# A change to a kernel

A Trainium2 kernel in Tile for eight cores. Each change is traced through the code before it is run; then its result is given, and at the end why.

## The inputs

From the reference program:

~~~python
kernel_name = 'mk_adj_preln_d2_adj_64_8a1050'
~~~

The reference program's inputs, by name, type and shape, before any split over the cores:

~~~text
x: bfloat16 [4096, 64]
adj: bfloat16 [4096, 4096]
L0_gnn_weight: bfloat16 [64, 64]
L0_gnn_bias: bfloat16 [64]
L1_gnn_weight: bfloat16 [64, 64]
L1_gnn_bias: bfloat16 [64]
~~~

## The kernel

This version passes the check below.

~~~python
import numpy as np
import ml_dtypes
from contextlib import ExitStack
from concourse import mybir
import concourse.bass as bass
F32 = mybir.dt.float32
BF = mybir.dt.bfloat16
F32R = mybir.dt.float32r
I16 = mybir.dt.int16
AF = mybir.ActivationFunctionType
ALU = mybir.AluOpType
AX = mybir.AxisListType
N = 4096
NB = 32
OWN = 4
C = 64
KF = 70
KU = 66
LN_EPS = 1e-5
CREG = 2.0 ** -10
BIG = 1e10
VMAX = float(2.0 * np.arctanh(np.float64(np.float32(1.0 - 1e-5))))
TINY = 6e-8
GRP = [list(range(8))]
QOFF = {3: 0, 2: 4096, 1: 7168, 0: 9216}
NF = 10240
SLOTS = [(3, 4, 4), (3, 0, 4), (2, 4, 4), (2, 0, 4), (1, 0, 8), (0, 0, 8)]
def input_shard_spec():
    eight = ("core_a", "core_b", "hbm")
    return {"adj": (eight, None), "x": (eight, None)}
def _consts():
    ident = np.eye(128, dtype=np.float32)
    tri = 12800.0 * ident - 128.0 * np.tril(np.ones((128, 128), np.float32), -1)
    cw = np.zeros((128, 32), np.float32)
    for b in range(NB):
        for k in range(16):
            cw[k, b] = -128.0 if 2 * k > b else 0.0
            cw[32 + k, b] = -128.0 if 2 * k + 1 > b else 0.0
    sel = np.zeros((128, 2), np.float32)
    sel[64, 0] = sel[96, 0] = 1.0
    sel[64:66, 1] = 1.0
    a = np.concatenate([ident, tri, cw, sel], axis=1)
    return a.astype(ml_dtypes.bfloat16)
class _Pinned:
    def __init__(self, tc, eng):
        self._tc, self._eng = tc, eng
    def __getattr__(self, name):
        f = getattr(self._eng, name)
        def call(*a, **k):
            return self._tc.keep_in_program_order(f(*a, **k))
        return call
def kernel(tc, ins, outs):
    nc = tc.nc
    out = outs[0]
    x, adj = ins["x"], ins["adj"]
    cst = _consts()
    cdram = nc.inline_tensor(cst, name="cst")
    V, S, P, T = (_Pinned(tc, e) for e in (nc.vector, nc.scalar, nc.gpsimd, nc.tensor))
    with ExitStack() as es:
        pool = es.enter_context(tc.sbuf_pool(name="main", bufs=1))
        sm = es.enter_context(tc.sbuf_pool(name="small", bufs=1))
        wk = es.enter_context(tc.sbuf_pool(name="work", bufs=3))
        psE = es.enter_context(tc.psum_pool(name="psE", bufs=2))
        psC = es.enter_context(tc.psum_pool(name="psC", bufs=2))
        psA = es.enter_context(tc.psum_pool(name="psA", bufs=1))
        xo = pool.tile([128, OWN, C], BF, name="xo")
        nc.sync.dma_start(out=xo[:], in_=x[:, :].rearrange("(k p) c -> p k c", p=128))
        aT = pool.tile([128, NB, 512], BF, name="aT")
        def load_at(c):
            nc.sync.dma_start_transpose(out=aT[:, c * 8:(c + 1) * 8, :], in_=adj[:, c * 1024:(c + 1) * 1024])
        load_at(3)
        cb = pool.tile([128, cst.shape[1]], BF, name="cb")
        nc.scalar.dma_start(out=cb[:], in_=cdram[:, :])
        S.preload_act_table_set("abs_reciprocal_sqrt_and_small")
        w0b = pool.tile([128, C], BF, name="w0b")
        w1b = pool.tile([128, C], BF, name="w1b")
        for q in range(2):
            nc.sync.dma_start(out=w0b[64 * q:64 * q + 64, :], in_=ins["L0_gnn_weight"][:, :])
            nc.sync.dma_start(out=w1b[64 * q:64 * q + 64, :], in_=ins["L1_gnn_weight"][:, :])
        bb = pool.tile([128, 2, C], BF, name="bb")
        nc.sync.dma_start(out=bb[:, 0, :], in_=ins["L0_gnn_bias"][:].unsqueeze(0).to_broadcast([128, C]))
        nc.sync.dma_start(out=bb[:, 1, :], in_=ins["L1_gnn_bias"][:].unsqueeze(0).to_broadcast([128, C]))
        ident, tri = cb[:, 0:128], cb[:, 128:256]
        cw, sel = cb[:, 256:288], cb[:, 288:290]
        epst = pool.tile([128, 1], F32, name="epst")
        P.memset(epst[:], LN_EPS)
        XN = pool.tile([128, OWN, KF], F32, name="XN")
        YN = pool.tile([128, OWN, KF], F32, name="YN")
        P.memset(XN[:, :, 67:68], 1.0)
        P.memset(YN[:, :, 67:68], 0.5)
        zk = pool.tile([128, KU], BF, name="zk")
        P.memset(zk[:], 0.0)
        ones32 = pool.tile([128, 32], BF, name="ones32")
        P.memset(ones32[:], 1.0)
        ind = pool.tile([128, 16, 32], BF, name="ind")
        P.memset(ind[:], 0.0)
        P.memset(ind[:].rearrange("p k r -> p (k r)")[:, 0:512:33], 1.0)
        m2 = pool.tile([128, 2], F32R, name="m2")
        P.memset(m2[:].bitcast(F32), -2.0)
        identf = pool.tile([128, 128], F32, name="identf")
        P.tensor_copy(identf[:], ident)
        tdbs = pool.tile([128, 4, 512], BF, name="tdbs")
        P.memset(tdbs[64:128, :, :], 0.0)
        XF = pool.tile([128, 512], F32R, name="XF")
        YF = pool.tile([128, 2, 8, 256], F32R, name="YF")
        XA = pool.tile([128, 512], F32R, name="XA")
        P.memset(XA[64:128, :].bitcast(F32), 0.0)
        P.memset(XF[64:128, :].bitcast(F32), 0.0)
        V.memset(YF[64:128, 0, :, :].bitcast(F32), 0.0)
        P.memset(YF[64:128, 1, :, :].bitcast(F32), 0.0)
        R = pool.tile([128, NF], BF, name="R")
        RA = pool.tile([128, NF], BF, name="RA")
        SS = pool.tile([128, NF], BF, name="SS")
        mw = pool.tile([128, NB, 512], BF, name="mw")
        td = psA.tile([128, 512], F32, name="td")
        dgt = psA.tile([128, 512], F32, name="ag")
        tds = pool.tile([128, 512], F32, name="tds")
        def stats(Xc, nb, tg):
            st = sm.tile([128, nb, 6], F32, name="st" + tg)
            mv = sm.tile([128, nb, 2], F32, name="mv" + tg)
            for k in range(nb):
                V.bn_stats(st[:, k, :], Xc[:, k, :])
            for k in range(nb):
                V.bn_aggr(mv[:, k, :], st[:, k, :])
            return mv
        def mask(c):
            V.tensor_scalar(out=mw[:, c * 8:(c + 1) * 8, :], in0=aT[:, c * 8:(c + 1) * 8, :], scalar1=0.0, scalar2=None, op0=ALU.not_equal)
        def totals(c):
            if c < 3:
                T.matmul(td[0:32, :], ident[:, 0:32], tdbs[:, c + 1, :], start=True, stop=False, tile_position=(0, 0))
                T.matmul(td[32:64, :], ident[:, 32:64], tdbs[:, c + 1, :], start=True, stop=False, tile_position=(0, 32))
            for k in range(4 * c, 4 * c + 4):
                f, l = k == 12, k == 4 * c + 3
                T.matmul(td[0:32, :], ind[:, k, :], mw[:, 2 * k, :], start=f, stop=l, tile_position=(0, 0))
                T.matmul(td[32:64, :], ind[:, k, :], mw[:, 2 * k + 1, :], start=f, stop=l, tile_position=(0, 32))
                l = k == 3
                T.matmul(dgt[64:96, :], ones32[:], aT[:, 2 * k, :], start=f, stop=l, tile_position=(0, 64))
                T.matmul(dgt[96:128, :], ones32[:], aT[:, 2 * k + 1, :], start=f, stop=l, tile_position=(0, 96))
        cts = {}
        def relu_mm(b):
            cts[b] = psC.tile([128, 512], F32, name="ct")
            T.matmul(cts[b][:], tri, mw[:, b, :], start=True, stop=False)
            T.matmul(cts[b][:], cw[:, b:b + 1].to_broadcast([128, 128]), tdbs[:, b // 8, :], start=False, stop=True)
        def relu(b, eng):
            o = mw[:, b, :].bitcast(I16)
            if eng is S:
                S.activation(o, cts[b][:], AF.Relu)
            else:
                V.tensor_scalar(out=o, in0=cts[b][:], scalar1=0.0, scalar2=None, op0=ALU.max)
        mv = stats(xo, OWN, "o")
        ro = sm.tile([128, OWN], F32, name="ro")
        S.activation(ro[:], mv[:, :, 1], AF.Abs_reciprocal_sqrt, bias=epst[:])
        zo = sm.tile([128, OWN, C], F32, name="zo")
        ho = pool.tile([128, OWN, C], BF, name="ho")
        sq = sm.tile([128, OWN, C], F32, name="sq")
        x2o = pool.tile([128, OWN], F32, name="x2o")
        for k in range(OWN):
            V.tensor_scalar(out=zo[:, k, :], in0=xo[:, k, :], scalar1=mv[:, k, 0:1], scalar2=ro[:, k:k + 1],
                            op0=ALU.subtract, op1=ALU.mult)
        for k in range(OWN):
            V.tensor_scalar(out=ho[:, k, :], in0=zo[:, k, :], scalar1=0.0, scalar2=None, op0=ALU.max)
            if k % 2 == 0:
                S.activation(sq[:, k, :], ho[:, k, :], AF.Square, accum_out=x2o[:, k:k + 1])
        for k in (1, 3):
            V.scalar_tensor_tensor(out=sq[:, k, :], in0=ho[:, k, :], scalar=1.0, in1=ho[:, k, :], op0=ALU.mult, op1=ALU.mult,
                                   accum_out=x2o[:, k:k + 1])
        omx = pool.tile([128, OWN], F32, name="omx")
        V.tensor_scalar(out=omx[:], in0=x2o[:], scalar1=-1.0, scalar2=1.0, op0=ALU.mult, op1=ALU.add)
        ax = sm.tile([128, OWN], F32, name="ax")
        V.tensor_scalar(out=ax[:], in0=x2o[:], scalar1=1.0 + CREG, scalar2=1e-9, op0=ALU.mult, op1=ALU.add)
        dd = sm.tile([128, OWN], F32, name="dd")
        V.tensor_scalar(out=dd[:], in0=omx[:], scalar1=0.0, scalar2=TINY, op0=ALU.is_equal, op1=ALU.mult)
        V.tensor_tensor(out=dd[:], in0=dd[:], in1=omx[:], op=ALU.add)
        alo = pool.tile([128, OWN], F32, name="alo")
        V.reciprocal(out=alo[:], in_=dd[:])
        V.tensor_scalar(out=YN[:, :, 68], in0=dd[:], scalar1=0.0, scalar2=None, op0=ALU.is_gt)
        V.tensor_scalar(out=YN[:, :, 69], in0=dd[:], scalar1=0.0, scalar2=None, op0=ALU.is_lt)
        V.tensor_tensor(out=YN[:, :, 0:64], in0=ho[:], in1=alo[:].unsqueeze(2).to_broadcast([128, OWN, C]), op=ALU.mult)
        V.tensor_copy(YN[:, :, 64:66], alo[:].unsqueeze(2).to_broadcast([128, OWN, 2]))
        V.tensor_tensor(out=YN[:, :, 66], in0=alo[:], in1=x2o[:], op=ALU.mult)
        V.tensor_scalar(out=XN[:, :, 0:64], in0=YN[:, :, 0:64], scalar1=-2.0, scalar2=None, op0=ALU.mult)
        V.tensor_tensor(out=ax[:], in0=ax[:], in1=alo[:], op=ALU.mult)
        V.tensor_scalar(out=XN[:, :, 66], in0=alo[:], scalar1=1.0 + CREG, scalar2=None, op0=ALU.mult)
        axh = sm.tile([128, OWN], BF, name="axh")
        V.tensor_copy(axh[:], ax[:])
        V.tensor_scalar(out=XN[:, :, 68], in0=YN[:, :, 69], scalar1=BIG, scalar2=None, op0=ALU.mult)
        V.tensor_scalar(out=XN[:, :, 69], in0=YN[:, :, 68], scalar1=BIG, scalar2=None, op0=ALU.mult)
        V.tensor_copy(XN[:, :, 64], axh[:])
        V.tensor_tensor(out=XN[:, :, 65], in0=ax[:], in1=axh[:], op=ALU.subtract)
        yown = pool.tile([KF, 512], F32R, name="yown")
        yps = psE.tile([128, 2, 512], F32, name="e")
        for q in (1, 0):
            for k in (2 * q, 2 * q + 1):
                T.transpose(yps[0:KF, q, (k % 2) * 128:(k % 2 + 1) * 128], YN[:, k, :], identf[:])
            S.activation(yown[:, 256 * q:256 * q + 256], yps[0:KF, q, 0:256], AF.Copy)
        P.tensor_copy(YF[0:1, 0, 0, 0:1], aT[0:1, 31, 0:1])
        xps = psE.tile([128, 2, 512], F32, name="e")
        for k in range(OWN):
            T.transpose(xps[0:KF, 0, k * 128:(k + 1) * 128], XN[:, k, :], identf[:])
        S.activation(XA[0:68, :], xps[0:68, 0, :], AF.Copy)
        S.activation(XF[0:KF, :], xps[0:KF, 0, :], AF.Copy)
        aab = pool.tile([128, OWN], F32, name="aab")
        V.scalar_tensor_tensor(out=aab[:], in0=alo[:], scalar=-1.0, in1=alo[:], op0=ALU.mult, op1=ALU.max)
        Hown = pool.tile([128, OWN, KU], BF, name="Hown")
        HB = pool.tile([128, 8 * OWN * KU + 32], BF, name="HB")
        P.memset(HB[:, 8 * OWN * KU:], 0.0)
        HBv = HB[:, 0:8 * OWN * KU].rearrange("p (r f) -> p r f", r=8)
        ub = sm.tile([128, OWN], F32, name="ub")
        V.scalar_tensor_tensor(out=ub[:], in0=x2o[:], scalar=1.0, in1=aab[:], op0=ALU.add, op1=ALU.mult)
        V.tensor_tensor(out=Hown[:, :, 0:64], in0=ho[:], in1=aab[:].unsqueeze(2).to_broadcast([128, OWN, C]), op=ALU.mult)
        V.tensor_copy(Hown[:, :, 64], ub[:])
        V.tensor_tensor(out=Hown[:, :, 65], in0=ub[:], in1=Hown[:, :, 64], op=ALU.subtract)
        with tc.collective(replica_groups=GRP, shared_outs=[YF[:]], sems=2) as cc:
            for q in (1, 0):
                cc.remote_dma_broadcast_einops(YF[0:KF, q, :, :], yown[:, 256 * q:256 * q + 256], remote_sem=cc.sems[q], repeat="R p f -> S p R f")
            for q in (1, 0):
                cc.wait_inc(cc.sems[q], 16, acquire=[YF[0:KF, q, :, :]])
        hops = psC.tile([128, 512], F32, name="ct")
        for k in range(OWN):
            for q in range(2):
                T.matmul(hops[64 * q:64 * q + 64, k * 128:(k + 1) * 128], ho[:, k, :], ident, start=True, stop=True, tile_position=(0, 64 * q))
        hoT = pool.tile([128, 512], BF, name="hoT")
        V.tensor_copy(hoT[:], hops[:])
        hwps = psC.tile([128, OWN, C], F32, name="ct")
        for k in range(OWN):
            T.matmul(hwps[:, k, :], hoT[0:64, k * 128:(k + 1) * 128], w0b[0:64, :], start=True, stop=True)
        hW = pool.tile([128, OWN, C], F32, name="hW")
        V.tensor_copy(hW[:], hwps[:])
        mask(3)
        P.tensor_tensor(out=yown[0:1, 0:512:256], in0=YF[0:1, 0, 7, 0:1].to_broadcast([1, 2]), in1=YF[0:1, 1, 7, 0:1].to_broadcast([1, 2]), op=ALU.add)
        P.tensor_copy(aT[0:1, 0:24:8, 0], yown[0:1, 0:1].to_broadcast([1, 3]))
        load_at(2)
        load_at(1)
        load_at(0)
        w0f = pool.tile([128, C], F32R, name="w0f")
        P.tensor_copy(w0f[:], w0b[:])
        w1f = pool.tile([128, C], F32R, name="w1f")
        P.tensor_scalar(out=w1f[:], in0=w1b[:], scalar1=2.0 ** 27, scalar2=None, op0=ALU.mult)
        selt = pool.tile([128, 1], F32, name="selt")
        P.tensor_copy(selt[:], sel[:, 0:1])
        selr = pool.tile([128, 2], F32R, name="selr")
        P.tensor_copy(selr[:], sel[:, 1:2].to_broadcast([128, 2]))
        identr = pool.tile([128, 128], F32R, name="identr")
        P.tensor_copy(identr[:], ident)
        aTq = aT[:].rearrange("p (r b) i -> p r b i", b=4)
        pq = {}
        qq = {}
        es_ = {}
        class Slot:
            def __init__(self, i):
                self.b, self.r0, self.nr = SLOTS[i]
                self.W = 128 * (self.b + 1)
                self.off = QOFF[self.b] + self.r0 * self.W
                self.width = self.nr * self.W
                self.per_bank = 512 // self.W
                self.tw = min(self.width, 2 * self.per_bank * self.W)
                self.nt = self.width // self.tw
            def of(self, t):
                return t[:, self.off:self.off + self.width]
            def part(self, t, j, base=None):
                o = self.off if base is None else base
                v = t[:, o + j * self.tw:o + (j + 1) * self.tw]
                return v.rearrange("p (k f) -> p k f", k=2)
            def rv(self, ap):
                return ap.rearrange("p (r f) -> p r f", f=self.W)
        SL = [Slot(i) for i in range(6)]
        def emm(i, j, mv, add):
            sl = SL[i]
            e = psE.tile([128, 2, 512], F32, name="e")
            es_[i, j] = e[:, :, 0:sl.per_bank * sl.W]
            sp = sl.part(SS, j)
            for bank in range(2):
                for m in range(sl.per_bank):
                    r = sl.r0 + (2 * j + bank) * sl.per_bank + m
                    o = e[:, bank, m * sl.W:(m + 1) * sl.W]
                    w = YF[:, sl.b // 2, r, (sl.b % 2) * 128:(sl.b % 2 + 1) * 128]
                    T.matmul(o, w, mv[:, 0:sl.W], start=True, stop=not add)
                    if add:
                        T.matmul(o, ident, sp[:, bank, m * sl.W:(m + 1) * sl.W], start=False, stop=True)
        def square(i, j):
            pq[i, j] = wk.tile([128, 2, 512], F32, name="pq", tag="pv")
            S.activation(pq[i, j][:, :, 0:SL[i].tw // 2], es_[i, j], AF.Square)
        def qop(i, j):
            if j == 0:
                qq[i] = wk.tile([128, 2048], BF, name="q", bufs=4)
            V.tensor_scalar(out=SL[i].part(qq[i], j, 0), in0=pq[i, j][:, :, 0:SL[i].tw // 2], scalar1=0.25, scalar2=1e-8,
                            op0=ALU.subtract, op1=ALU.max)
        def rop(i):
            S.activation(SL[i].of(R), qq[i][:, 0:SL[i].width], AF.Abs_reciprocal_sqrt)
        def sop(i, eng):
            eng.tensor_tensor(out=SL[i].of(SS), in0=qq[i][:, 0:SL[i].width], in1=SL[i].of(R), op=ALU.mult)
        def ra(i, eng):
            sl = SL[i]
            eng.tensor_tensor(out=sl.rv(sl.of(RA)), in0=sl.rv(sl.of(R)), in1=aTq[:, sl.r0:sl.r0 + sl.nr, sl.b, 0:sl.W], op=ALU.mult)
        side = {0: (3, [], [("t", 3)], []),
                1: (None, [31], [30, 29], [28]),
                2: (None, [27], [26, ("m", 2)], [25]),
                3: (2, [24], [("t", 2), ("m", 1)], []),
                4: (1, [23], [22, ("t", 1), 21], [20]),
                5: (0, [("m", 0)], [19, ("T", 0)], [18])}
        pool_s = (0, 1)
        ra_at = {0: (0,), 2: (1,), 3: (2,), 4: (3,), 5: (4, 5)}
        def do(items, eng):
            for it in items:
                if it[0] == "m":
                    mask(it[1])
                elif it[0] == "t":
                    V.tensor_copy(tdbs[0:64, it[1], :], td[0:64, :])
                else:
                    S.activation(tdbs[0:64, it[1], :], td[0:64, :], AF.Copy)
        order = [(i, j) for i in range(6) for j in range(SL[i].nt)]
        emm(0, 0, XA, False)
        emm(0, 1, XA, False)
        square(0, 0)
        square(0, 1)
        qop(0, 0)
        for i in range(6):
            tot, pre, post, act = side[i]
            nxt = [] if i == 5 else [(i + 1, j) for j in range(SL[i + 1].nt)]
            if nxt:
                emm(*nxt[0], XA, False)
                square(*nxt[0])
            rl = [b for b in act + pre + post if not isinstance(b, tuple)]
            if SL[i].nt > 1:
                qop(i, 1)
            for b in rl[:1]:
                relu_mm(b)
                relu(b, S if b in act else V)
            rop(i)
            if len(nxt) > 1:
                emm(*nxt[1], XA, False)
                square(*nxt[1])
            for b in pre:
                if isinstance(b, tuple):
                    do([b], V)
                elif b != rl[0]:
                    relu_mm(b)
                    relu(b, V)
            if nxt:
                qop(*nxt[0])
            if i > 0 and i - 1 not in pool_s:
                sop(i - 1, V)
            if tot is not None and not [b for b in post if not isinstance(b, tuple)]:
                totals(tot)
                tot = None
            for b in post:
                if isinstance(b, tuple):
                    if b[0] in "tT" and tot is not None:
                        totals(tot)
                        tot = None
                    do([b], V)
                elif b != rl[0]:
                    relu_mm(b)
                    relu(b, V)
            if i in pool_s:
                sop(i, P)
            for k in ra_at.get(i, ()):
                if k == 1:
                    P.tensor_copy(HB[0:1, 8 * OWN * KU:8 * OWN * KU + 3], aT[0:1, 0:24:8, 511])
                    with tc.collective(replica_groups=GRP, shared_outs=[HB[:]], sems=1) as cc:
                        cc.remote_dma_broadcast_einops(HBv, Hown[:].rearrange("p a b -> p (a b)"), remote_sem=cc.sems[0], repeat="R p f -> S p R f")
                        cc.wait_inc(cc.sems[0], 16, acquire=[HB[:]])
                ra(k, P)
        sop(5, V)
        S.activation(tds[64:128, :], dgt[64:128, :], AF.Copy)
        S.preload_act_table_set("natural_log")
        ag = psA.tile([128, 512], F32, name="ag")
        vts = {}
        Fs = {b: SS[:, QOFF[b]:QOFF[b] + 1024 * b].rearrange("p (r f) -> p r f", r=8) for b in (3, 2, 1)}
        Fr = {b: RA[:, QOFF[b]:QOFF[b] + 1024 * b].rearrange("p (r f) -> p r f", r=8) for b in (3, 2, 1)}
        hb_of = lambda r, b: HB[:, (4 * r + b) * KU:(4 * r + b + 1) * KU]
        def finish(i):
            sl = SL[i]
            v = vts[i][:, 0:sl.width]
            V.tensor_scalar(out=v, in0=v, scalar1=VMAX, scalar2=None, op0=ALU.min)
            if sl.b:
                n = 128 * sl.b
                V.tensor_tensor(out=Fs[sl.b][:, sl.r0:sl.r0 + sl.nr, :], in0=sl.rv(v)[:, :, 0:n], in1=sl.rv(sl.of(R))[:, :, 0:n], op=ALU.mult)
            V.tensor_tensor(out=v, in0=v, in1=sl.of(RA), op=ALU.mult)
        def aggm(i):
            sl = SL[i]
            for r in range(sl.nr):
                T.matmul(ag[0:KU, 0:sl.W], hb_of(sl.r0 + r, sl.b), vts[i][:, r * sl.W:(r + 1) * sl.W], start=False, stop=False)
        def send(b):
            with tc.collective(replica_groups=GRP, shared_outs=[Fr[b]], sems=1) as cc:
                (rs,) = cc.sems
                cc.remote_dma_broadcast_einops(Fr[b], Fs[b], remote_sem=rs, rearrange="R P S F -> S P R F")
                cc.wait_inc(rs, 16, acquire=[Fr[b]])
        mrs = {}
        def recv_t(b, a):
            ct = psC.tile([128, 8, 128], BF, name="ct")
            for r in range(8):
                T.transpose(ct[:, r, :], Fr[b][:, r, a * 128:(a + 1) * 128], ident)
            mrs[b, a] = wk.tile([128, 8, 128], BF, name="mr")
            V.tensor_tensor(out=mrs[b, a][:], in0=ct[:], in1=aTq[:, :, a, b * 128:(b + 1) * 128], op=ALU.mult)
        def recv_agg(b, a):
            for r in range(8):
                T.matmul(ag[0:KU, b * 128:(b + 1) * 128], hb_of(r, a), mrs[b, a][:, r, :], start=False, stop=False)
        late = list(range(17, -1, -1))
        def lates(n):
            out_ = [late.pop(0) for _ in range(min(n, len(late)))]
            return out_
        def tiles(i):
            sl = SL[i]
            vts[i] = wk.tile([128, 2048], BF, name="vt", tag="pv")
            for j in range(sl.nt):
                emm(i, j, XF, j == 0)
                bs = lates(1 if i == 0 and j == 0 else 2)
                for b in bs[:1]:
                    relu_mm(b)
                src = es_[i, j]
                if j:
                    z = wk.tile([128, 2, 512], F32, name="z", tag="q", bufs=4)
                    src = z[:, :, 0:sl.tw // 2]
                    V.tensor_tensor(out=src, in0=es_[i, j], in1=sl.part(SS, j), op=ALU.add)
                S.activation(sl.part(vts[i], j, 0), src, AF.Ln, scale=2.0)
                for k, b in enumerate(bs):
                    if k:
                        relu_mm(b)
                    relu(b, S)
        tiles(0)
        tiles(1)
        finish(0)
        dgp = psC.tile([128, OWN], F32, name="ct")
        for k in range(OWN):
            T.matmul(dgp[:, k:k + 1], tds[64:128, k * 128:(k + 1) * 128], selt[64:128, 0:1], start=True, stop=True)
        kk = pool.tile([128, OWN], F32, name="kk")
        k1 = pool.tile([128, OWN], F32, name="k1")
        V.tensor_scalar(out=kk[:], in0=dgp[:], scalar1=1e-8, scalar2=-2.0, op0=ALU.max, op1=ALU.mult)
        V.reciprocal(out=kk[:], in_=kk[:])
        lam = sm.tile([128, OWN], F32, name="lam")
        V.scalar_tensor_tensor(out=lam[:], in0=omx[:], scalar=1e-15, in1=aab[:], op0=ALU.max, op1=ALU.mult)
        V.tensor_tensor(out=kk[:], in0=kk[:], in1=lam[:], op=ALU.mult)
        V.scalar_tensor_tensor(out=k1[:], in0=kk[:], scalar=-1.0, in1=omx[:], op0=ALU.mult, op1=ALU.mult)
        tiles(2)
        finish(1)
        send(3)
        T.matmul(ag[0:KU, :], zk[:], hoT[:], start=True, stop=False)
        aggm(0)
        tiles(3)
        finish(2)
        aggm(1)
        tiles(4)
        finish(3)
        send(2)
        aggm(2)
        recv_t(3, 0)
        tiles(5)
        finish(4)
        send(1)
        recv_t(3, 1)
        recv_agg(3, 0)
        aggm(3)
        for b in lates(18):
            relu_mm(b)
            relu(b, S)
        recv_t(3, 2)
        recv_agg(3, 1)
        finish(5)
        aggm(4)
        recv_agg(3, 2)
        recv_t(2, 0)
        recv_t(2, 1)
        aggm(5)
        recv_agg(2, 0)
        recv_agg(2, 1)
        recv_t(1, 0)
        recv_agg(1, 0)
        T.matmul(ag[0:KU, :], zk[:], hoT[:], start=False, stop=True)
        S.preload_act_table_set("abs_reciprocal_sqrt_and_small")
        agt = wk.tile([128, 2, 512], F32R, name="agt", tag="q", bufs=4)
        prt = wk.tile([128, 2, 512], F32R, name="prt", tag="q", bufs=4)
        ags, prod = agt[:, 0, :], prt[:, 0, :]
        S.activation(ags[0:KU, :], ag[0:KU, :], AF.Copy)
        V.tensor_tensor(out=prod[0:64, :], in0=ag[0:64, :], in1=hoT[0:64, :], op=ALU.mult)
        at = psE.tile([128, 2, 512], F32, name="e")
        up = psC.tile([128, OWN, 2], F32, name="ct")
        for k in range(OWN):
            ks = slice(k * 128, (k + 1) * 128)
            T.matmul(at[:, 0, k * C:(k + 1) * C], ags[0:64, ks], w0f[0:64, :], start=True, stop=True)
        for k in range(OWN):
            ks = slice(k * 128, (k + 1) * 128)
            T.matmul(up[:, k, :], prod[0:64, ks], m2[0:64, :], start=True, stop=False)
            T.matmul(up[:, k, :], ags[0:KU, ks], selr[0:KU, :], start=False, stop=True)
        dm = psE.tile([128, 2, 512], F32, name="e")
        def keep_warm(n):
            for k in range(n):
                T.matmul(dm[:, k % 2, :], ident, mw[:, k, :], start=True, stop=True)
        keep_warm(20)
        tr = pool.tile([128, OWN, C], F32, name="tr")
        ta = pool.tile([128, OWN, C], F32, name="ta")
        k2 = sm.tile([128, OWN], F32, name="k2")
        for k in range(OWN):
            V.scalar_tensor_tensor(out=ta[:, k, :], in0=at[:, 0, k * C:(k + 1) * C], scalar=k1[:, k:k + 1], in1=bb[:, 0, :], op0=ALU.mult, op1=ALU.add)
        V.tensor_tensor(out=k2[:], in0=up[:, :, 0], in1=kk[:], op=ALU.mult)
        n2 = sm.tile([128, OWN], F32, name="n2")
        for k in range(OWN):
            V.scalar_tensor_tensor(out=tr[:, k, :], in0=hW[:, k, :], scalar=k2[:, k:k + 1], in1=ta[:, k, :], op0=ALU.mult, op1=ALU.add)
            S.activation(sq[:, k, :], tr[:, k, :], AF.Square, accum_out=n2[:, k:k + 1])
        n = sm.tile([128, OWN], F32, name="n")
        rn = sm.tile([128, OWN], F32, name="rn")
        V.tensor_scalar(out=n[:], in0=n2[:], scalar1=1e-30, scalar2=None, op0=ALU.max)
        S.activation(rn[:], n[:], AF.Abs_reciprocal_sqrt, scale=2.0 ** 24)
        S.preload_act_table_set("exp_and_others")
        V.scalar_tensor_tensor(out=n[:], in0=n[:], scalar=2.0 ** 12, in1=rn[:], op0=ALU.mult, op1=ALU.mult)
        th = sm.tile([128, OWN], F32, name="th")
        S.activation(th[:], n[:], AF.Tanh)
        V.scalar_tensor_tensor(out=th[:], in0=th[:], scalar=2.0 ** 12, in1=rn[:], op0=ALU.mult, op1=ALU.mult)
        S.preload_act_table_set("abs_reciprocal_sqrt_and_small")
        x1 = pool.tile([128, OWN, C], F32, name="x1")
        for k in range(OWN):
            V.scalar_tensor_tensor(out=x1[:, k, :], in0=tr[:, k, :], scalar=th[:, k:k + 1], in1=xo[:, k, :], op0=ALU.mult, op1=ALU.add)
        mv = stats(x1, OWN, "o")
        ro = sm.tile([128, OWN], F32, name="ro2")
        S.activation(ro[:], mv[:, :, 1], AF.Abs_reciprocal_sqrt, bias=epst[:])
        mr = sm.tile([128, OWN], F32, name="mr")
        V.scalar_tensor_tensor(out=mr[:], in0=mv[:, :, 0], scalar=-1.0, in1=ro[:], op0=ALU.mult, op1=ALU.mult)
        hb = pool.tile([128, OWN, C], BF, name="hb")
        zb = sm.tile([128, OWN, C], BF, name="zb")
        for k in range(OWN):
            if k >= 2:
                S.activation(hb[:, k, :], x1[:, k, :], AF.Relu, bias=mr[:, k:k + 1], scale=ro[:, k:k + 1])
            else:
                V.tensor_scalar(out=zb[:, k, :], in0=x1[:, k, :], scalar1=ro[:, k:k + 1], scalar2=mr[:, k:k + 1], op0=ALU.mult, op1=ALU.add)
        V.tensor_scalar(out=hb[:, 0:2, :], in0=zb[:, 0:2, :], scalar1=0.0, scalar2=None, op0=ALU.max)
        sup = wk.tile([128, 8, OWN * C], BF, name="sup", tag="q", bufs=4)
        with tc.collective(replica_groups=GRP, shared_outs=[sup[:]], sems=1) as cc:
            (recv,) = cc.sems
            cc.remote_dma_broadcast_einops(sup[:], hb[:].rearrange("p a b -> p (a b)"), remote_sem=recv, repeat="R p f -> S p R f")
            cc.wait_inc(recv, 16, acquire=[sup[:]])
        V.tensor_tensor(out=x1[:], in0=x1[:], in1=bb[:, 1:2, :].to_broadcast([128, OWN, C]), op=ALU.add)
        xtp = psC.tile([128, 512], F32, name="ct")
        for k in range(OWN):
            T.transpose(xtp[0:64, k * 128:(k + 1) * 128], x1[:, k, :], identf[:])
        fx = wk.tile([128, 2, 512], F32R, name="fx", tag="q", bufs=4)
        ax_ = [wk.tile([128, 2, 512], F32R, name="ax%d" % q, tag="q", bufs=4)[:, 0, 0:256] for q in range(2)]
        x1T = fx[0:64, 0, :]
        V.tensor_copy(x1T, xtp[0:64, :])
        keep_warm(5)
        acc = psC.tile([128, 512], F32, name="ct")
        for b in range(NB):
            h2 = b % 2
            T.matmul(acc[64 * h2:64 * h2 + 64, :], sup[:, b // 4, (b % 4) * C:(b % 4 + 1) * C], mw[:, b, :],
                     start=(b < 2), stop=(b >= NB - 2), tile_position=(0, 64 * h2))
        av = acc[:].rearrange("p (i t) -> p t i", t=2)
        V.tensor_copy(ax_[0], av[:, 0, :])
        S.activation(ax_[1], av[:, 1, :], AF.Copy)
        op = psE.tile([128, 2, 512], F32, name="e")
        opv = op[:, 0, 0:256].rearrange("p (k c) -> p k c", c=C)
        for k in range(OWN):
            T.matmul(opv[:, k, :], x1T[:, k::OWN], identr[0:64, 0:64], start=True, stop=False)
            T.matmul(opv[:, k, :], ax_[k % 2][:, k // 2::2], w1f[:], start=False, stop=True)
        ob = pool.tile([128, OWN * C], BF, name="ob")
        V.tensor_copy(ob[:], op[:, 0, 0:256])
        fin = wk.tile([128, 8, OWN * C], BF, name="fin", tag="q", bufs=4)
        with tc.collective(replica_groups=GRP, shared_outs=[fin[:]], sems=1) as cc:
            (recv,) = cc.sems
            cc.remote_dma_broadcast_einops(fin[:], ob[:], remote_sem=recv, repeat="R p f -> S p R f")
            cc.wait_inc(recv, 16, acquire=[fin[:]])
        ov = out[:, :].rearrange("(r p k) c -> p r (k c)", r=8, p=128)
        nc.sync.dma_start(out=ov[:, 0:4, :], in_=fin[:, 0:4, :])
        nc.scalar.dma_start(out=ov[:, 4:8, :], in_=fin[:, 4:8, :])
~~~

## The check

Each version is built for the chip and then run in the instruction-level simulator with its race detector on. The run must end, and the outputs must be finite and agree with the reference within bounds. A version can fail by a data race, a semaphore race, a deadlock, NaN or inf, wrong values, a read of memory that it has not written, or a refusal by the build. The simulator fills memory that was never written with NaN and refuses most reads of bytes that still belong to an earlier tile. Tile gives a tile its slot at its first write; tiles of one tag take their slots in the order in which the code first writes them, while other ready work may be reordered; a deadlock over slots is found when the kernel is built.

## Change 1, to the kernel above

~~~diff
--- before.py
+++ after.py
@@ -84,10 +84,22 @@
         cw, sel = cb[:, 256:288], cb[:, 288:290]
         epst = pool.tile([128, 1], F32, name="epst")
         P.memset(epst[:], LN_EPS)
+        YF = pool.tile([128, 2, 8, 256], F32R, name="YF")
+        V.memset(YF[64:128, 0, :, :].bitcast(F32), 0.0)
+        P.memset(YF[64:128, 1, :, :].bitcast(F32), 0.0)
         XN = pool.tile([128, OWN, KF], F32, name="XN")
         YN = pool.tile([128, OWN, KF], F32, name="YN")
         P.memset(XN[:, :, 67:68], 1.0)
         P.memset(YN[:, :, 67:68], 0.5)
+        identf = pool.tile([128, 128], F32, name="identf")
+        P.tensor_copy(identf[:], ident)
+        XF = pool.tile([128, 512], F32R, name="XF")
+        XA = pool.tile([128, 512], F32R, name="XA")
+        P.memset(XA[64:128, :].bitcast(F32), 0.0)
+        P.memset(XF[64:128, :].bitcast(F32), 0.0)
+        HB = pool.tile([128, 8 * OWN * KU + 32], BF, name="HB")
+        P.memset(HB[:, 8 * OWN * KU:], 0.0)
+        P.tensor_copy(YF[0:1, 0, 0, 0:1], aT[0:1, 31, 0:1])
         zk = pool.tile([128, KU], BF, name="zk")
         P.memset(zk[:], 0.0)
         ones32 = pool.tile([128, 32], BF, name="ones32")
@@ -97,17 +109,8 @@
         P.memset(ind[:].rearrange("p k r -> p (k r)")[:, 0:512:33], 1.0)
         m2 = pool.tile([128, 2], F32R, name="m2")
         P.memset(m2[:].bitcast(F32), -2.0)
-        identf = pool.tile([128, 128], F32, name="identf")
-        P.tensor_copy(identf[:], ident)
         tdbs = pool.tile([128, 4, 512], BF, name="tdbs")
         P.memset(tdbs[64:128, :, :], 0.0)
-        XF = pool.tile([128, 512], F32R, name="XF")
-        YF = pool.tile([128, 2, 8, 256], F32R, name="YF")
-        XA = pool.tile([128, 512], F32R, name="XA")
-        P.memset(XA[64:128, :].bitcast(F32), 0.0)
-        P.memset(XF[64:128, :].bitcast(F32), 0.0)
-        V.memset(YF[64:128, 0, :, :].bitcast(F32), 0.0)
-        P.memset(YF[64:128, 1, :, :].bitcast(F32), 0.0)
         R = pool.tile([128, NF], BF, name="R")
         RA = pool.tile([128, NF], BF, name="RA")
         SS = pool.tile([128, NF], BF, name="SS")
@@ -188,12 +191,11 @@
         V.tensor_copy(XN[:, :, 64], axh[:])
         V.tensor_tensor(out=XN[:, :, 65], in0=ax[:], in1=axh[:], op=ALU.subtract)
         yown = pool.tile([KF, 512], F32R, name="yown")
-        yps = psE.tile([128, 2, 512], F32, name="e")
         for q in (1, 0):
-            for k in (2 * q, 2 * q + 1):
-                T.transpose(yps[0:KF, q, (k % 2) * 128:(k % 2 + 1) * 128], YN[:, k, :], identf[:])
-            S.activation(yown[:, 256 * q:256 * q + 256], yps[0:KF, q, 0:256], AF.Copy)
-        P.tensor_copy(YF[0:1, 0, 0, 0:1], aT[0:1, 31, 0:1])
+            yps = psC.tile([128, 512], F32, name="ct")
+            for k in range(2):
+                T.transpose(yps[0:KF, k * 128:(k + 1) * 128], YN[:, 2 * q + k, :], identf[:])
+            S.activation(yown[:, 256 * q:256 * q + 256], yps[0:KF, 0:256], AF.Copy)
         xps = psE.tile([128, 2, 512], F32, name="e")
         for k in range(OWN):
             T.transpose(xps[0:KF, 0, k * 128:(k + 1) * 128], XN[:, k, :], identf[:])
@@ -202,8 +204,6 @@
         aab = pool.tile([128, OWN], F32, name="aab")
         V.scalar_tensor_tensor(out=aab[:], in0=alo[:], scalar=-1.0, in1=alo[:], op0=ALU.mult, op1=ALU.max)
         Hown = pool.tile([128, OWN, KU], BF, name="Hown")
-        HB = pool.tile([128, 8 * OWN * KU + 32], BF, name="HB")
-        P.memset(HB[:, 8 * OWN * KU:], 0.0)
         HBv = HB[:, 0:8 * OWN * KU].rearrange("p (r f) -> p r f", r=8)
         ub = sm.tile([128, OWN], F32, name="ub")
         V.scalar_tensor_tensor(out=ub[:], in0=x2o[:], scalar=1.0, in1=aab[:], op0=ALU.add, op1=ALU.mult)
@@ -292,14 +292,14 @@
         def ra(i, eng):
             sl = SL[i]
             eng.tensor_tensor(out=sl.rv(sl.of(RA)), in0=sl.rv(sl.of(R)), in1=aTq[:, sl.r0:sl.r0 + sl.nr, sl.b, 0:sl.W], op=ALU.mult)
-        side = {0: (3, [], [("t", 3)], []),
-                1: (None, [31], [30, 29], [28]),
-                2: (None, [27], [26, ("m", 2)], [25]),
-                3: (2, [24], [("t", 2), ("m", 1)], []),
-                4: (1, [23], [22, ("t", 1), 21], [20]),
-                5: (0, [("m", 0)], [19, ("T", 0)], [18])}
-        pool_s = (0, 1)
-        ra_at = {0: (0,), 2: (1,), 3: (2,), 4: (3,), 5: (4, 5)}
+        side = {0: (3, [], [("t", 3), 31], []),
+                1: (None, [30], [29, 28], [27]),
+                2: (None, [26], [("m", 2)], [25]),
+                3: (2, [24], [("t", 2), ("m", 1), 23], []),
+                4: (1, [22], [21, ("t", 1), ("m", 0)], [20, 19]),
+                5: (0, [18], [17, ("T", 0), 16, 15], [14, 13])}
+        pool_s = (0, 1, 2, 3)
+        ra_at = {0: (0,), 4: (1, 2), 5: (3,)}
         def do(items, eng):
             for it in items:
                 if it[0] == "m":
@@ -330,6 +330,9 @@
             if len(nxt) > 1:
                 emm(*nxt[1], XA, False)
                 square(*nxt[1])
+            for b in act[1:]:
+                relu_mm(b)
+                relu(b, S)
             for b in pre:
                 if isinstance(b, tuple):
                     do([b], V)
@@ -369,18 +372,20 @@
         Fs = {b: SS[:, QOFF[b]:QOFF[b] + 1024 * b].rearrange("p (r f) -> p r f", r=8) for b in (3, 2, 1)}
         Fr = {b: RA[:, QOFF[b]:QOFF[b] + 1024 * b].rearrange("p (r f) -> p r f", r=8) for b in (3, 2, 1)}
         hb_of = lambda r, b: HB[:, (4 * r + b) * KU:(4 * r + b + 1) * KU]
+        ms = {}
         def finish(i):
             sl = SL[i]
             v = vts[i][:, 0:sl.width]
             V.tensor_scalar(out=v, in0=v, scalar1=VMAX, scalar2=None, op0=ALU.min)
+            ms[i] = wk.tile([128, 2048], BF, name="m", tag="q", bufs=4)
+            V.tensor_tensor(out=ms[i][:, 0:sl.width], in0=v, in1=sl.of(RA), op=ALU.mult)
             if sl.b:
                 n = 128 * sl.b
                 V.tensor_tensor(out=Fs[sl.b][:, sl.r0:sl.r0 + sl.nr, :], in0=sl.rv(v)[:, :, 0:n], in1=sl.rv(sl.of(R))[:, :, 0:n], op=ALU.mult)
-            V.tensor_tensor(out=v, in0=v, in1=sl.of(RA), op=ALU.mult)
         def aggm(i):
             sl = SL[i]
             for r in range(sl.nr):
-                T.matmul(ag[0:KU, 0:sl.W], hb_of(sl.r0 + r, sl.b), vts[i][:, r * sl.W:(r + 1) * sl.W], start=False, stop=False)
+                T.matmul(ag[0:KU, 0:sl.W], hb_of(sl.r0 + r, sl.b), ms[i][:, r * sl.W:(r + 1) * sl.W], start=False, stop=False)
         def send(b):
             with tc.collective(replica_groups=GRP, shared_outs=[Fr[b]], sems=1) as cc:
                 (rs,) = cc.sems
@@ -396,31 +401,57 @@
         def recv_agg(b, a):
             for r in range(8):
                 T.matmul(ag[0:KU, b * 128:(b + 1) * 128], hb_of(r, a), mrs[b, a][:, r, :], start=False, stop=False)
-        late = list(range(17, -1, -1))
+        late = list(range(12, -1, -1))
         def lates(n):
-            out_ = [late.pop(0) for _ in range(min(n, len(late)))]
-            return out_
-        def tiles(i):
+            for _ in range(n):
+                relu_mm(late[0])
+                relu(late.pop(0), S)
+        def tiles(i, n):
             sl = SL[i]
             vts[i] = wk.tile([128, 2048], BF, name="vt", tag="pv")
             for j in range(sl.nt):
                 emm(i, j, XF, j == 0)
-                bs = lates(1 if i == 0 and j == 0 else 2)
-                for b in bs[:1]:
-                    relu_mm(b)
-                src = es_[i, j]
-                if j:
-                    z = wk.tile([128, 2, 512], F32, name="z", tag="q", bufs=4)
-                    src = z[:, :, 0:sl.tw // 2]
-                    V.tensor_tensor(out=src, in0=es_[i, j], in1=sl.part(SS, j), op=ALU.add)
-                S.activation(sl.part(vts[i], j, 0), src, AF.Ln, scale=2.0)
-                for k, b in enumerate(bs):
-                    if k:
-                        relu_mm(b)
-                    relu(b, S)
-        tiles(0)
-        tiles(1)
+            S.activation(sl.part(vts[i], 0, 0), es_[i, 0], AF.Ln, scale=2.0)
+            if sl.nt > 1:
+                z = wk.tile([128, 2, 512], F32, name="z", tag="q", bufs=4)
+                zv = z[:, :, 0:sl.tw // 2]
+                V.tensor_tensor(out=zv, in0=es_[i, 1], in1=sl.part(SS, 1), op=ALU.add)
+                lates(1)
+                S.activation(sl.part(vts[i], 1, 0), zv, AF.Ln, scale=2.0)
+                lates(n - 1)
+            else:
+                lates(n)
+        tiles(0, 2)
+        tiles(1, 3)
         finish(0)
+        ra(4, V)
+        tiles(2, 2)
+        finish(1)
+        send(3)
+        T.matmul(ag[0:KU, :], zk[:], hoT[:], start=True, stop=False)
+        aggm(0)
+        ra(5, V)
+        tiles(3, 2)
+        finish(2)
+        aggm(1)
+        tiles(4, 2)
+        finish(3)
+        send(2)
+        aggm(2)
+        recv_t(3, 0)
+        tiles(5, 0)
+        finish(4)
+        send(1)
+        recv_t(3, 1)
+        recv_agg(3, 0)
+        aggm(3)
+        recv_t(3, 2)
+        recv_agg(3, 1)
+        finish(5)
+        aggm(4)
+        recv_agg(3, 2)
+        recv_t(2, 0)
+        lates(2)
         dgp = psC.tile([128, OWN], F32, name="ct")
         for k in range(OWN):
             T.matmul(dgp[:, k:k + 1], tds[64:128, k * 128:(k + 1) * 128], selt[64:128, 0:1], start=True, stop=True)
@@ -432,37 +463,9 @@
         V.scalar_tensor_tensor(out=lam[:], in0=omx[:], scalar=1e-15, in1=aab[:], op0=ALU.max, op1=ALU.mult)
         V.tensor_tensor(out=kk[:], in0=kk[:], in1=lam[:], op=ALU.mult)
         V.scalar_tensor_tensor(out=k1[:], in0=kk[:], scalar=-1.0, in1=omx[:], op0=ALU.mult, op1=ALU.mult)
-        tiles(2)
-        finish(1)
-        send(3)
-        T.matmul(ag[0:KU, :], zk[:], hoT[:], start=True, stop=False)
-        aggm(0)
-        tiles(3)
-        finish(2)
-        aggm(1)
-        tiles(4)
-        finish(3)
-        send(2)
-        aggm(2)
-        recv_t(3, 0)
-        tiles(5)
-        finish(4)
-        send(1)
-        recv_t(3, 1)
-        recv_agg(3, 0)
-        aggm(3)
-        for b in lates(18):
-            relu_mm(b)
-            relu(b, S)
-        recv_t(3, 2)
-        recv_agg(3, 1)
-        finish(5)
-        aggm(4)
-        recv_agg(3, 2)
-        recv_t(2, 0)
         recv_t(2, 1)
+        recv_agg(2, 0)
         aggm(5)
-        recv_agg(2, 0)
         recv_agg(2, 1)
         recv_t(1, 0)
         recv_agg(1, 0)
~~~

### Trace

1. The hunks, in order.
 - Hunks 1 and 2 move `YF`, `identf`, `XF`, `XA` and their memsets earlier, and bring up `HB` with its pad memset and the one-element copy into `YF[0:1, 0, 0, 0:1]`.
 - Hunk 3 moves the `YN` transposes from one `psE` tile "e" to two `psC` tiles "ct".
 - Hunk 4 drops the old `HB` allocation and pad memset.
 - Hunk 5 rewrites `side`, `pool_s` and `ra_at`. This redistributes relu blocks, masks, totals copies, SS products and RA products.
 - Hunk 6 adds a loop over `act[1:]` on ScalarE.
 - Hunk 7 adds `ms`, tag "q", in `finish`, and reads it in `aggm`.
 - Hunk 8 shortens `late` to 12..0, restructures `tiles`, and puts `ra(4, V)` and `ra(5, V)` in the tail.
 - Hunk 9 moves the `dgp` block later and reorders the closing recv and agg calls.

2. Hunks 1, 2 and 4: does the earlier copy into `YF[0:1, 0, 0, 0:1]` read something unwritten? It reads `aT[0:1, 31, 0:1]`, which belongs to `load_at(3)` (chunks 24..31), issued earlier in the text. The dependency is tracked, so GpSimd waits there. The GpSimd operations now behind it (`zk`, `ind`, `tdbs`) only start later. `identf` still reads `cb` after its load. `HB`'s pad is written before its collective, and all 8 * 4 * 66 = 2112 data columns are filled by the broadcast. `YF` partitions 64..127 are memset before the broadcast rewrites 0..69. Nothing is lost.

3. Hunk 3: does `yps` as [128, 512] F32 fit? It takes 2 KiB, one bank. Trip q=1 transposes YN[:,2] and YN[:,3] into columns 0..255 and copies them to `yown[:, 256:512]`. Trip q=0 uses the second slot for blocks 0 and 1. ScalarE reads `yps[0:70, 0:256]`, exactly what TensorE wrote. `hops` later takes the first slot once that copy has released it. This closes.

4. Hunk 5, coverage: is every block relu'd once? The integers in `side` are 31; 30, 29, 28, 27; 26, 25; 24, 23; 22, 21, 20, 19; 18, 17, 16, 15, 14, 13. That makes 1+4+2+2+4+6 = 19, and `late` has 13 more, so 32 blocks, none twice. The new `act[1:]` loop serves 19 (trip 4) and 13 (trip 5). Their lists begin 20 and 14, which are `rl[0]`, so neither is issued twice.

5. Hunk 5, order against `tdbs`. `relu_mm(b)` contains `T.matmul(cts[b][:], cw[:, b:b + 1].to_broadcast([128, 128]), tdbs[:, b // 8, :], start=False, stop=True)`, contracting over all 128 partitions. `tdbs[64:128]` is memset to 0.0. `tdbs[0:64, c, :]` is written only by `do` on ("t", c) or ("T", c). Is each group's copy written before its first relu?

6. Trip i=0 by hand. `side[0]` is `(3, [], [("t", 3), 31], [])`, so tot=3, pre=[], post=[("t", 3), 31], act=[]. The line `rl = [b for b in act + pre + post if not isinstance(b, tuple)]` gives rl=[31].
 - `qop(0, 1)` follows, then `for b in rl[:1]:` calls `relu_mm(31)` and `relu(31, V)`, ahead of `rop(0)` and ahead of the post loop.
 - 31 // 8 = 3, so the matmul reads `tdbs[:, 3, :]` on partitions 0..127.
 - Has anything written `tdbs[0:64, 3, :]` by then? No `totals` or `do` call precedes trip 0. The only earlier writer is the memset of partitions 64..127.
 - The test `not [b for b in post if not isinstance(b, tuple)]` is false because 31 is in post, so `totals(3)` is put off to the post loop. There ("t", 3) calls `totals(3)` and then copies `td` into `tdbs[0:64, 3, :]`. When the post loop reaches 31, `b != rl[0]` is false and it is skipped.
 - The placement of 31 after ("t", 3) in the list therefore has no effect: it is emitted first.

7. Can the scheduler reorder this into safety? Tile tracks the read and the later write as a write-after-read pair in code order, so the copy must follow the matmul. Moreover TensorE calls go through `_Pinned`, which keeps program order. The read of 64 unwritten partitions is thus certain. Do the zero weights in `cw` mask it? Rows 0..15 and 32..47 carry either 0 or -128, the others zero, and zero times the NaN fill is still NaN.

8. A second consequence of the same order: `relu(31, V)` overwrites `mw[:, 31, :]` in place before `totals(3)` sums `mw[:, 31, :]` with k=15. That sum would then count relu'd int16 bits instead of the 0/1 mask. In the old `side[0]`, rl was empty and trip 1 began with 31 after ("t", 3), which is why both orders held before.

9. The other trips. Trip 1 starts with rl[0]=27, group 3, after ("t", 3). Trip 3 starts with 24, group 3; 23 follows ("t", 2). Trip 4's 20 is group 2. Trip 5's rl[0]=14 is group 1, copied at trip 4, and `late` 12..8 is group 1 and 7..0 group 0, after ("T", 0). `mask(1)` at trip 3 precedes `totals(1)`, and `mask(0)` at trip 4 precedes `totals(0)`. Only trip 0 is out of order.

10. Hunks 5 to 8, RA and SS. `ra(1)` and `ra(2)` are issued at trip 4, `ra(3)` at trip 5, and `ra(4, V)`, `ra(5, V)` before `finish(4)` and `finish(5)`. `sop` for 0..3 on GpSimd uses SBUF operands only. In `finish`, `ms` reads RA before `send` overwrites the Fr region, since `send(3)` follows `finish(1)`. These close.

11. Tag "q", 4 slots: after q5 come z0, z1, m0, z2, m1, then `aggm(0)` frees m0, then z3, m2 and so on. z0 and z1 are freed by their Ln, and m0's slot is released by `aggm(0)`, issued before m2 is written. No cycle appears. `dgp` in `psC` still reads `tds` written before the tail.

12. Weighing: the read of `tdbs[0:64, 3, :]` in trip 0 is certain and comes before any effect of the spoiled totals of step 8. The forecast is a failure by reading memory never written. NaN spreading from it, and wrong totals, would be later signs of the same misplacement.

Verdict before the run: it reads memory that it has not written, or goes out of bounds (chance of passing: 3 in 100).

### Result

The version read memory that it had not written, or went out of bounds.

~~~text
concourse.bass_interp.WorkerFailure: Worker process crashed during simulation: 1 (exit code 1), 2 (exit code 1), 3 (exit code 1), 4 (exit code 1), 5 (exit code 1), 6 (exit code 1), 7 (exit code 1), 8 (exit code 1)
Worker 1 raised RuntimeError: Attempt to read data for sbuf tensor tdbs_155 (id: 24) accessed memory that's partially uninitialized
(The other workers' errors are in this exception's `raised`, and on stderr.)
~~~

## Trying a fix

Step 6 already found this fault. The message names `tdbs_155` as partially uninitialized: that is tile `tdbs`, whose partitions 0..63 of group 3 are unwritten when trip 0 issues `relu_mm(31)`. A repair must issue block 31 after `("t", 3)`, which also cures step 8's order.

~~~diff
--- before.py
+++ after.py
@@ -321,5 +321,5 @@
                 emm(*nxt[0], XA, False)
                 square(*nxt[0])
-            rl = [b for b in act + pre + post if not isinstance(b, tuple)]
+            rl = [b for b in act + pre + post if not isinstance(b, tuple)] if i else []
             if SL[i].nt > 1:
                 qop(i, 1)
@@ -353,5 +353,5 @@
                         tot = None
                     do([b], V)
-                elif b != rl[0]:
+                elif b not in rl[:1]:
                     relu_mm(b)
                     relu(b, V)
~~~

Trip 0 now has an empty `rl`, so nothing runs early; the post loop issues `totals(3)`, the copy into `tdbs[0:64, 3, :]`, then block 31 once. Later trips keep their order, and the coverage stays at 32 blocks. No tile or byte is added. The remaining risk is a hidden fault in the tail: the `ms` tiles in tag "q" or the later RA products. Counting at most two live `ms` tiles beside one `z` shows none. Chance of passing: 88 in 100.

The patched version passed the check.

The run confirms that trip 0 now copies the totals before block 31 and that no second fault shows; the patched version was not run on a chip. The patch cures the order and gives up only the faulty hoist of 31 ahead of `rop(0)`. The `pre` loop still tests `b != rl[0]`: a plain entry in the empty `pre` of `side[0]` would fail on an empty `rl`. That place deserves `rl[:1]` too.

## Why change 1 failed

The check refuses this read of bytes never written, and Tile orders conflicting accesses as the code issues them, so a copy placed after a matmul that reads its bytes cannot feed it. Before the change `side[0]` held only `("t", 3)`: `rl` was empty in trip 0 and nothing could be hoisted.

A chip would be harmed too (not run). Column 31 of `cw` is all zero, so finite stale bytes would vanish in that product. But `relu(31, V)` also overwrites `mw[:, 31, :]` before `totals(3)` sums it, and that total enters blocks 24 to 30 with weight -128, and the lower blocks too, since each later `totals(c)` starts from `tdbs[:, c + 1, :]`.

The trace in hindsight. Step 6 decided it; step 5 posed the right question. Step 8 is false where it says "trip 1 began with 31 after ("t", 3)": the old `side[1]` is `(None, [31], [30, 29], [28])`, so `rl` was `[28, 31, 30, 29]` and 28 was hoisted. Both lie in group 3, so the protection holds. Recounts stand: 19 blocks in `side` plus 13 in `late`, and 2112 columns of `HB`.

The result settles that the read is refused before the NaN of step 7 can spread. The spoiled total of step 8 follows from the same hoist, and the patched version lacks it. That version keeps the allocations, transposes, RA and SS order and tag "q" order closed in steps 2, 3, 10 and 11.

To carry over. When items are moved between ordered work lists, run the selection code on each new list: a filter that skips markers and hoists the first plain item can move it ahead of the marker that produces its input.
